# A change to a kernel

A Trainium2 kernel in raw Bass. Each change is traced through the code before it is run; then its result is given, and at the end why.

## The inputs

From the reference program:

~~~python
kernel_name = 'mk_prb_d1_jaxref_r4_e74d09'
~~~

The reference program's inputs, by name, type and shape:

~~~text
L0_attn_x: float32 [4, 2048, 256]
L0_attn_Wq: float32 [256, 256]
L0_attn_bq: float32 [256]
L0_attn_Wk: float32 [256, 256]
L0_attn_bk: float32 [256]
L0_attn_Wv: float32 [256, 256]
L0_attn_bv: float32 [256]
L0_attn_Wo: float32 [256, 256]
L0_attn_bo: float32 [256]
L0_ffn_k0: bool [512, 1024]
L0_ffn_k1: bool [1024, 1024]
L0_ffn_k2: bool [1024, 256]
L0_ffn_s0: float32 []
L0_ffn_s1: float32 []
L0_ffn_s2: float32 []
~~~

## The kernel

This version passes the check below. Parts that the changes do not touch are left out, as marked.

~~~python
from contextlib import ExitStack
import numpy as np
import concourse.bass as bass
from concourse import mybir
ALU = mybir.AluOpType
ACT = mybir.ActivationFunctionType
AX = mybir.AxisListType
F32 = mybir.dt.float32
F32R = mybir.dt.float32r
BF16 = mybir.dt.bfloat16
U8 = mybir.dt.uint8
I32 = mybir.dt.int32
P = 128
B, N, D, H = 4, 2048, 256, 16
DH = D // H
T = B * N
G = B * H
F = 1024
C = 512
NC = T // C
CB = N // C
TT = C // P
DT = D // P
FT = F // P
KT = N // P
PARTS = 2
AUG = 3 * DH
ROWS = AUG + PARTS
EPS = 1e-5
PART_BUFS = 4
FFN_WEIGHTS_AT = 4
COLUMNS = [CB // 2 * (r % 2) + r // 2 for r in range(CB)]
HALF = DH // 2
SCALE = 1.0 / float(np.sqrt(np.float32(D)))
SAFE = 40.0
THETA = 10000.0
HEADS = 4
PASSES = G // HEADS
STEPS = HEADS * KT
PBUF = 4
FFN_FROM = 2
PIECES = 4
SUMS = 2 * FT
FIRST, SECOND, THIRD = range(3)
GROUPS = (FT // 2, FT // 2, 1)
GROUPS_PER_PASS = sum(GROUPS)
BURSTS = (2, 1, 2, 2, 1) * 2
ROUNDS = [(KT * j + sum(BURSTS[:n]), BURSTS[n]) for j in range(HEADS) for n in range(len(BURSTS))]
PROJECT_AT = (3 * len(BURSTS) + 1, 3 * len(BURSTS) + 4)
VISITS_PER_ROUND = ((4, 2, 2), (3, 3, 2), (6, 5, 5))
K_LAST = FT - 2
def stage_parts(layer):
    if layer < THIRD:
        return [(0, k, low) for k in range((DT, FT)[layer]) for low in range(2)]
    return [(t, k, low) for ks in (range(K_LAST), range(K_LAST, FT)) for t in range(TT // 2) for k in ks for low in range(2)]
def visits():
    out = []
    for layer in (FIRST, SECOND, THIRD):
        parts = [(layer, group, stage, *part) for group in range(GROUPS[layer]) for stage in range(2) for part in stage_parts(layer)]
        while parts:
            for count in VISITS_PER_ROUND[layer]:
                out.append(parts[:count])
                parts = parts[count:]
    return out
def first_of(layer, stage, part):
    return part == stage_parts(layer)[0]
def last_of(layer, stage, part):
    return part == stage_parts(layer)[-1]
def rounds():
    left, out, ends = visits(), [], []
    for at, (first, count) in enumerate(ROUNDS):
        n = 3 if count == 2 else 0
        out.append(left[:n])
        ends.append([(layer, group) for visit in left[:n] for layer, group, stage, *part in visit
                     if stage == 1 and last_of(layer, stage, tuple(part))])
        left = left[n:]
    assert not left
    return out, ends
VISITS, ENDS = rounds()
def number_of(i, layer, group):
    return GROUPS_PER_PASS * i + sum(GROUPS[:layer]) + group
def ahead(b, r, n):
    return (b, r + n) if r + n < CB else (b + 1, r + n - CB)
def exists(last_batch, r, n):
    return not last_batch or r + n < CB
def prepare(nc, a, w, scratch):
    ctx = ExitStack()
    with ctx:
        def sb(name, shape, dt):
            return ctx.enter_context(nc.sbuf_tensor(name, shape, dt))
        def sem(name):
            return ctx.enter_context(nc.semaphore(name))
# ... lines 93 to 95 left out
        eps = sb("eps", [P, 1], F32)
        minus_one = sb("minus_one", [P, 1], F32)
        std = sb("std", [P, 2, TT], F32)
        rstd = sb("rstd", [P, 2, TT], F32)
        shift_ln = sb("shift_ln", [P, 2, TT], F32)
        xn = sb("xn", [P, 2, TT, D], F32)
        x_hi = sb("xn_hi", [P, 2, DT, C], F32R)
        x_lo = sb("xn_lo", [P, 2, DT, C], F32R)
        cos = sb("cos", [P, N], F32)
        sin = sb("sin", [P, N], F32)
        wqk = sb("wqk", [P, 2, DT, D], F32)
        wqk_hi = sb("wqk_hi", [P, 2, DT, 2, P], F32R)
        wqk_lo = sb("wqk_lo", [P, 2, DT, 2, P], F32R)
# ... lines 109 to 120 left out
        norms = sb("norms", [P, C], F32)
        v_sb = sb("v_sb", [P, 2, H, TT, DH], F32)
        k0 = sb("k0", [P, 2 * DT, F], U8)
        k1 = sb("k1", [P, FT, F], U8)
# ... lines 125 to 140 left out
        ps_t = ctx.enter_context(nc.psum_tensor("ps_t", [P, DT, C], F32))
        ps_p = ctx.enter_context(nc.psum_tensor("ps_p", [P, 2, 2, C], F32))
        ps_n = ctx.enter_context(nc.psum_tensor("ps_n", [2 * 32, C], F32))
        ps_v = ctx.enter_context(nc.psum_tensor("ps_v", [P, TT // 2, D], F32))
# ... lines 145 to 156 left out
        w_split = sem("w_split")
        signs_ready = sem("signs_ready")
        d0_ready = sem("d0_ready")
        xn_ready = sem("xn_ready")
        xn_turned = sem("xn_turned")
        x_high = sem("x_high")
        x_split = sem("x_split")
        x_stored = [sem(f"x_stored{u}") for u in range(2)]
        proj_ready = sem("proj_ready")
        square_ready = sem("square_ready")
        products_ready = sem("products_ready")
        v_done = sem("v_done")
        v_ready = sem("v_ready")
        v_stored = [sem(f"v_stored{u}") for u in range(2)]
        norm_done = sem("norm_done")
        norm_used = sem("norm_used")
# ... lines 173 to 182 left out
        zero_ready = sem("zero_ready")
        fill_ready = sem("fill_ready")
        fill_stored = sem("fill_stored")
        x_c = a["x"].rearrange("b (r t p) d -> (b r) p t d", p=P, t=TT)
        q_out = scratch["q"].rearrange("(a m) (b p) (r n) -> b m r p a n", m=2, p=P, n=C)
        k_out = scratch["k"].rearrange("(a m) (b p) (r n) -> b m r p a n", m=2, p=P, n=C)
        hi_out = scratch["xn_hi"].rearrange("c (k p) n -> c p k n", p=P)
        lo_out = scratch["xn_lo"].rearrange("c (k p) n -> c p k n", p=P)
        v_out = scratch["v"].rearrange("(b h) p (r t) d -> b r p h (t d)", b=B, r=CB)
        of_pairs = wqk[:].rearrange("p n k (m two) -> p n k m two", two=2)
        block = ctx.enter_context(nc.Block())
        def here(c):
            return slice((c % CB) * C, (c % CB + 1) * C)
        @block.sync
        def _(sp):
# ... lines 198 to 209 left out
            sp.dma_start(k1[:], a["k1"].rearrange("(k p) n -> p k n", p=P)).then_inc(ffn_loaded, 16)
            sp.dma_start(k2[:], a["k2"].rearrange("(k p) n -> p k n", p=P)).then_inc(ffn_loaded, 16)
            sp.wait_ge(zero_ready, 1)
            sp.dma_start(scratch["shift"][1], fill[:].bitcast(F32)).then_inc(fill_stored, 16)
            def store_x(c):
                u = c % 2
                sp.wait_ge(x_split, c + 1)
                sp.dma_start(hi_out[c], x_hi[:, u].bitcast(F32)).then_inc(x_stored[u], 16)
                sp.dma_start(lo_out[c], x_lo[:, u].bitcast(F32)).then_inc(x_stored[u], 16)
            def store_parts(n):
                b, r, j = n // (4 * CB), n // 4 % CB, n % 4
                u = n % PART_BUFS
                sp.wait_ge(parts_ready, n + 1)
                to = q_out[b, j, COLUMNS[r]] if j < 2 else k_out[b, j % 2, r]
                sp.dma_start(to, parts[:, u].bitcast(F32)).then_inc(parts_stored[u], 16)
            store_x(0)
            for c in range(NC):
                if c > 0:
                    store_parts(4 * c - 2)
                    store_parts(4 * c - 1)
                if c + 1 < NC:
                    store_x(c + 1)
                store_parts(4 * c)
                store_parts(4 * c + 1)
                sp.wait_ge(v_ready, 2 * c + 2)
                sp.dma_start(v_out[c // CB, c % CB], v_sb[:, c % 2].rearrange("p h t d -> p h (t d)")).then_inc(v_stored[c % 2], 16)
            store_parts(4 * NC - 2)
            store_parts(4 * NC - 1)
            sp.wait_ge(fill_ready, 2)
            sp.dma_start(scratch["shift"][0], fill[:].bitcast(F32)).then_inc(fill_stored, 16)
            sp.wait_ge(fill_stored, 32)
            for u in range(2):
                sp.wait_ge(x_stored[u], 32 * (NC // 2))
                sp.wait_ge(v_stored[u], 16 * (NC // 2))
            for u in range(PART_BUFS):
                sp.wait_ge(parts_stored[u], 16 * (4 * NC // PART_BUFS))
        @block.scalar
        def _(act):
            def load_x(c):
                act.dma_start(x_chunk[:, c % 2], x_c[c]).then_inc(chunk_loaded[c % 2], 16)
            def deviation(c):
                u = c % 2
                act.wait_ge(var_ready, c + 1)
                nc.scalar.activation(std[:, u], moments[:, u, :, 1], ACT.Sqrt, bias=eps[:, 0:1]).then_inc(std_ready, 1)
            def normalise(c):
                u = c % 2
                act.wait_ge(ln_ready, c + 1)
                if c >= 2:
                    act.wait_ge(xn_turned, c - 1)
                for t in range(TT):
                    last = nc.scalar.activation(xn[:, u, t], x_chunk[:, u, t], ACT.Identity,
                                                bias=shift_ln[:, u, t:t + 1], scale=rstd[:, u, t:t + 1])
                last.then_inc(xn_ready, 1)
                if c + 2 < NC:
                    act.wait_ge(xn_ready, c + 1)
                    load_x(c + 2)
            def high(c):
                u = c % 2
                act.wait_ge(xn_turned, c + 1)
                if c >= 2:
                    act.wait_ge(x_stored[u], 32 * (c // 2))
                nc.scalar.activation(x_hi[:, u].rearrange("p k n -> p (k n)"), ps_t[:].rearrange("p k n -> p (k n)"),
                                     ACT.Copy).then_inc(x_high, 1)
            def part(n):
                c, j, u = n // 4, n % 4, n % PART_BUFS
                act.wait_ge(turn_done, n + 1)
                if j == 0 and c >= 2:
                    act.wait_ge(norm_done, c - 1)
                nc.scalar.activation(square[:, c % 2, j], turned[:, n % 3], ACT.Square).then_inc(square_ready, 1)
                if n >= PART_BUFS:
                    act.wait_ge(parts_stored[u], 16 * (n // PART_BUFS))
                nc.scalar.activation(parts[:, u, 0], turned[:, n % 3], ACT.Copy).then_inc(part_high, 1)
            def values(c, half):
                u = c % 2
                act.wait_ge(v_done, 2 * c + half + 1)
                if c >= 2 and half == 0:
                    act.wait_ge(v_stored[u], 16 * (c // 2))
                t = slice(half * TT // 2, (half + 1) * TT // 2)
                nc.scalar.activation(v_sb[:, u, :, t].rearrange("p h t d -> p t h d"), ps_v[:].rearrange("p t (h d) -> p t h d", d=DH),
                                     ACT.Copy).then_inc(v_ready, 1)
            def ffn_weights(r):
                if r == 0:
                    act.wait_ge(d0_ready, 1)
                    act.wait_ge(signs_ready, 1)
                    act.wait_ge(ffn_loaded, 16 * 6)
                if r < DT:
                    nc.scalar.activation(w["w0"][:, r], d0[:, r], ACT.Copy, scale=sign[:, 0:1])
                nc.scalar.activation(w["w1"][:, r], k1[:, r], ACT.Identity, bias=sign_n[:, 1:2], scale=sign2[:, 1:2])
                nc.scalar.activation(w["w2"][:, r], k2[:, r], ACT.Identity, bias=minus_one[:, 0:1], scale=2.0)
            load_x(0)
            load_x(1)
            deviation(0)
            normalise(0)
            high(0)
            deviation(1)
            normalise(1)
            deviation(2)
            act.wait_ge(weights_loaded, 16 * 6)
            for c in range(NC):
                if c > 0:
                    part(4 * c - 2)
                    part(4 * c - 1)
                if c + 1 < NC:
                    high(c + 1)
                values(c, 0)
                part(4 * c)
                if c + 2 < NC:
                    normalise(c + 2)
                part(4 * c + 1)
                if c + 3 < NC:
                    deviation(c + 3)
                if FFN_WEIGHTS_AT <= c < FFN_WEIGHTS_AT + FT:
                    ffn_weights(c - FFN_WEIGHTS_AT)
                values(c, 1)
            part(4 * NC - 2)
            part(4 * NC - 1)
            act.wait_ge(bound2_ready, 1)
            nc.scalar.activation(bound[:], bound2[:], ACT.Sqrt).then_inc(bound_ready, 1)
        @block.tensor
        def _(pe):
            def turn(c):
                u = c % 2
                pe.wait_ge(xn_ready, c + 1)
                if c > 0:
                    pe.wait_ge(x_split, c)
                for t in range(TT):
                    for k in range(DT):
                        last = nc.tensor.transpose(ps_t[:, k, t * P:(t + 1) * P], xn[:, u, t, k * P:(k + 1) * P], ident[:])
                last.then_inc(xn_turned, 1)
            def project(n):
                c, of = n // 2, n % 2
                u = c % 2
                if n == 0:
                    pe.wait_ge(w_split, 1)
                if of == 0:
                    pe.wait_ge(x_split, c + 1)
                if n >= 2:
                    pe.wait_ge(products_ready, 2 * n - 2)
                for m in range(2):
                    for k in range(DT):
                        w_hi, w_lo = wqk_hi[:, of, k, m], wqk_lo[:, of, k, m]
                        to = ps_p[:, n % 2, m]
                        nc.tensor.matmul(to, w_hi, x_hi[:, u, k], start=(k == 0), stop=False)
                        nc.tensor.matmul(to, w_hi, x_lo[:, u, k], start=False, stop=False)
                        last = nc.tensor.matmul(to, w_lo, x_hi[:, u, k], start=False, stop=(k == DT - 1))
                last.then_inc(proj_ready, 1)
            def values(c, half):
                u = c % 2
                if 2 * c + half > 0:
                    pe.wait_ge(v_ready, 2 * c + half)
                for n in range(TT // 2):
                    t = half * TT // 2 + n
                    at = slice(t * P, (t + 1) * P)
                    for k in range(DT):
                        nc.tensor.matmul(ps_v[:, n], x_hi[:, u, k, at], wv_hi[:, k], start=(k == 0), stop=False)
                        nc.tensor.matmul(ps_v[:, n], x_hi[:, u, k, at], wv_lo[:, k], start=False, stop=False)
                        last = nc.tensor.matmul(ps_v[:, n], x_lo[:, u, k, at], wv_hi[:, k], start=False, stop=(k == DT - 1))
                last.then_inc(v_done, 1)
            def lengths(c):
                pe.wait_ge(square_ready, 4 * c + 4)
                if c == 0:
                    pe.wait_ge(consts_ready, 1)
                else:
                    pe.wait_ge(norm_used, c)
                for j in range(4):
                    rows = slice(32 * (j // 2), 32 * (j // 2 + 1))
                    last = nc.tensor.matmul(ps_n[rows], per_head[:], square[:, c % 2, j], start=(j % 2 == 0), stop=(j % 2 == 1))
                last.then_inc(norm_done, 1)
# ... lines 378 to 389 left out
            pe.wait_ge(worst_ready, 1)
            nc.tensor.transpose(ps_t[0:1, 0, 0:P], worst[:], ident[:]).then_inc(worst_turned, 1)
            pe.wait_ge(bound_ready, 1)
            nc.tensor.matmul(ps_t[0:G, 1, 0:1], ones[:], bound[:], start=True, stop=True).then_inc(bound_spread, 1)
        @block.gpsimd
        def _(pool):
            pool.wait_ge(weights_loaded, 16 * 6)
            pool.wait_ge(w_high, 1)
            for m in range(2):
                for n in range(2):
                    nc.gpsimd.tensor_tensor(wqk_lo[:, n, :, m], of_pairs[:, n, :, :, m], wqk_hi[:, n, :, m].bitcast(F32), ALU.subtract)
            nc.gpsimd.tensor_tensor(wv_lo[:], wv[:], wv_hi[:].bitcast(F32), ALU.subtract).then_inc(w_split, 1)
            def low(n):
                pool.wait_ge(part_high, n + 1)
                p = parts[:, n % PART_BUFS]
                nc.gpsimd.tensor_tensor(p[:, 1], turned[:, n % 3], p[:, 0].bitcast(F32), ALU.subtract).then_inc(parts_ready, 1)
            for n in range(4 * NC):
                u = n % 2
                pool.wait_ge(products_ready, n + 1)
                if n >= 3:
                    pool.wait_ge(parts_ready, n - 2)
                nc.gpsimd.tensor_tensor(turned[:, n % 3], by_cos[:, u], by_sin[:, u], ALU.add if n % 2 else ALU.subtract).then_inc(turn_done, 1)
                if n > 0:
                    low(n - 1)
            low(4 * NC - 1)
        @block.vector
        def _(dve):
            steps = [0]
            def done(ins, on=None):
                steps[0] += 1
                ins.then_inc(bound_step, 1)
                dve.wait_ge(bound_step, steps[0])
            def sums(c):
                u = c % 2
                dve.wait_ge(chunk_loaded[u], 16 * (c // 2 + 1))
                for t in range(TT):
                    last = nc.vector.bn_stats(stats[:, u, t], x_chunk[:, u, t])
                last.then_inc(stat_done, 1)
                dve.wait_ge(stat_done, c + 1)
                for t in range(TT):
                    last = nc.vector.bn_aggr(moments[:, u, t], stats[:, u, t])
                last.then_inc(var_ready, 1)
            def factors(c):
                u = c % 2
                dve.wait_ge(std_ready, c + 1)
                nc.vector.reciprocal(rstd[:, u], std[:, u]).then_inc(rstd_done, 1)
                dve.wait_ge(rstd_done, c + 1)
                nc.vector.scalar_tensor_tensor(out=shift_ln[:, u], in0=moments[:, u, :, 0], scalar=-1.0, in1=rstd[:, u],
                                               op0=ALU.mult, op1=ALU.mult).then_inc(ln_ready, 1)
            def products(n):
                c, pair, out, u = n // 4, n // 2, n % 2, n % 2
                if out == 0:
                    dve.wait_ge(proj_ready, pair + 1)
                if n >= 2:
                    dve.wait_ge(turn_done, n - 1)
                of = pair % 2
                nc.vector.scalar_tensor_tensor(out=by_cos[:, u], in0=ps_p[:, of, out], scalar=bqk[:, of, out:out + 1], in1=cos[:, here(c)],
                                               op0=ALU.add, op1=ALU.mult)
                nc.vector.scalar_tensor_tensor(out=by_sin[:, u], in0=ps_p[:, of, 1 - out], scalar=bqk[:, of, 1 - out:2 - out], in1=sin[:, here(c)],
                                               op0=ALU.add, op1=ALU.mult).then_inc(products_ready, 1)
            def low(c):
                u = c % 2
                dve.wait_ge(x_high, c + 1)
                nc.vector.tensor_tensor(x_lo[:, u].rearrange("p k n -> p (k n)"), ps_t[:].rearrange("p k n -> p (k n)"),
                                        x_hi[:, u].rearrange("p k n -> p (k n)").bitcast(F32), ALU.subtract).then_inc(x_split, 1)
            def keep_norms(c):
                dve.wait_ge(norm_done, c + 1)
                if c > 0:
                    dve.wait_ge(norm_used, c)
                nc.vector.tensor_tensor(norms[0:2 * 32], norms[0:2 * 32], ps_n[:], ALU.max).then_inc(norm_used, 1)
            def bound_scores():
                dve.wait_ge(norm_used, NC)
                nc.vector.tensor_reduce(worst[:], norms[:], AX.X, ALU.max).then_inc(worst_ready, 1)
                dve.wait_ge(worst_turned, 1)
                done(nc.vector.tensor_copy(worst_row[:], ps_t[0:1, 0, 0:P]))
                done(nc.vector.tensor_tensor(prod[:], worst_row[:, 0:32], worst_row[:, 32:2 * 32], ALU.mult))
                nc.vector.tensor_reduce(bound2[:], prod[:], AX.X, ALU.max).then_inc(bound2_ready, 1)
                dve.wait_ge(bound2_ready, 1)
                nc.vector.tensor_scalar(w["loose"][:], bound2[:], (SAFE / SCALE) ** 2, 0.0, ALU.is_le, ALU.is_equal).then_inc(fill_ready, 1)
            def spread_bound():
                dve.wait_ge(bound_spread, 1)
                done(nc.vector.tensor_scalar(bcol[:], ps_t[0:G, 1, 0:1], -1.0, None, ALU.mult))
                dve.wait_ge(fill_stored, 16)
                nc.vector.tensor_scalar(fill[:], fill[:].bitcast(F32), bcol[:, 0:1], None, ALU.add).then_inc(fill_ready, 1)
# ... lines 474 to 492 left out
            for c in range(NC):
# ... lines 494 to 505 left out
                if c == 1:
                    dve.wait_ge(ffn_loaded, 16 * 6)
                    nc.vector.tensor_tensor(d0[:], k0[:, 0:DT], k0[:, DT:2 * DT], ALU.subtract).then_inc(d0_ready, 1)
                    done(nc.vector.tensor_scalar(sign2[:], s_in[:], 0.0, 2.0, ALU.is_ge, ALU.mult))
                    done(nc.vector.tensor_scalar(sign[:], sign2[:], -1.0, None, ALU.add))
# ... lines 511 to 518 left out
def maxima(nc, w, scratch):
    ctx = ExitStack()
    with ctx:
        def sb(name, shape, dt):
            return ctx.enter_context(nc.sbuf_tensor(name, shape, dt))
        def sem(name):
            return ctx.enter_context(nc.semaphore(name))
# ... lines 526 to 529 left out
        ps = ctx.enter_context(nc.psum_tensor("ps_max", [P, 2, N], F32))
# ... lines 531 to 539 left out
        def _(sp):
            loose = sp.value_load(w["loose"][0:1, 0:1], min_val=0, max_val=1)
            with sp.If(loose > 0):
                with sp.Fori(0, G) as g:
                    sp.wait_ge(scores_ready, KT * g + KT)
                    k_head, q_head = heads_of(scratch)
                    sp.dma_start(k_rows[0:2 * DH, :].bitcast(F32), k_head[g]).then_inc(rows_loaded, 16)
                    sp.dma_start(k_rows[2 * DH:AUG, :].bitcast(F32), k_head[g, 0:2]).then_inc(rows_loaded, 16)
                    sp.dma_start(q_rows[0:DH, :].bitcast(F32), q_head[g, 0:2]).then_inc(rows_loaded, 16)
                    sp.dma_start(q_rows[DH:2 * DH, :].bitcast(F32), q_head[g, 0:2]).then_inc(rows_loaded, 16)
                    sp.dma_start(q_rows[2 * DH:AUG, :].bitcast(F32), q_head[g, 2:4]).then_inc(rows_loaded, 16)
                    sp.wait_ge(shift_ready, g + 1)
                    for n in range(PARTS):
# ... lines 553 to 555 left out
        def _(pe):
            loose = pe.value_load(w["loose"][0:1, 0:1], min_val=0, max_val=1)
            with pe.If(loose > 0):
                pe.sem_inc(scores_ready, KT)
                with pe.Fori(0, G) as g:
                    pe.wait_ge(rows_loaded, 16 * 5 * g + 16 * 5)
                    for t in range(KT):
                        pe.wait_ge(scores_used, KT * g + (t + 1))
                        for c in range(CB):
                            last = nc.tensor.matmul(ps[:, t % 2, c * C:(c + 1) * C], q_rows[:, t * P:(t + 1) * P],
                                                    k_rows[:, c * C:(c + 1) * C], start=True, stop=True)
                        last.then_inc(scores_ready, 1)
                pe.wait_ge(scores_used, KT * G + 2)
        @block.vector
        def _(dve):
            loose = dve.value_load(w["loose"][0:1, 0:1], min_val=0, max_val=1)
            with dve.If(loose > 0):
                dve.sem_inc(scores_used, 2)
                dve.sem_inc(shift_stored, 16 * PARTS)
                with dve.Fori(0, G) as g:
                    for t in range(KT):
                        dve.wait_ge(scores_ready, KT * g + (KT + t + 1))
                        nc.vector.tensor_reduce(least[:, t:t + 1], ps[:, t % 2], AX.X, ALU.max, negate=True).then_inc(scores_used, 1)
                    dve.wait_ge(scores_used, KT * g + (KT + 2))
                    dve.wait_ge(shift_stored, 16 * PARTS * g + 16 * PARTS)
                    nc.vector.tensor_copy(parts[:, 0], least[:]).then_inc(split_step, 1)
                    dve.wait_ge(split_step, g + 1)
                    nc.vector.tensor_tensor(parts[:, 1], least[:], parts[:, 0].bitcast(F32), ALU.subtract).then_inc(shift_ready, 1)
GROUP_ROWS = P // 2
LOADS = 2 * (2 + 4)
def heads_of(scratch):
    return (scratch[name].rearrange("am (g e) n -> g am e n", e=HALF) for name in ("k", "q"))
def load_rows(sp, scratch, g, q_rows, k_rows, loaded):
    k_head, q_head = heads_of(scratch)
    shift = scratch["shift"].rearrange("a g (w n) -> g w a n", w=2)
    q_flat = q_rows.rearrange("p h n -> p (h n)")
    for w in range(2):
        at = GROUP_ROWS * w
        here = slice(w * N // 2, (w + 1) * N // 2)
        sp.dma_start(k_rows[at:at + 2 * DH, :].bitcast(F32), k_head[g]).then_inc(loaded, 16)
        sp.dma_start(k_rows[at + 2 * DH:at + AUG, :].bitcast(F32), k_head[g, 0:2]).then_inc(loaded, 16)
        sp.dma_start(q_flat[at:at + DH].bitcast(F32), q_head[g, 0:2, :, here]).then_inc(loaded, 16)
        sp.dma_start(q_flat[at + DH:at + 2 * DH].bitcast(F32), q_head[g, 0:2, :, here]).then_inc(loaded, 16)
        sp.dma_start(q_flat[at + 2 * DH:at + AUG].bitcast(F32), q_head[g, 2:4, :, here]).then_inc(loaded, 16)
        sp.dma_start(q_flat[at + AUG:at + ROWS].bitcast(F32), shift[g, w]).then_inc(loaded, 16)
def attend(nc, a, w, scratch, out):
    ctx = ExitStack()
    with ctx:
        def sb(name, shape, dt):
            return ctx.enter_context(nc.sbuf_tensor(name, shape, dt))
        def sem(name):
            return ctx.enter_context(nc.semaphore(name))
        k_rows = sb("k_rows", [P, 2, N], F32R)
        q_rows = sb("q_rows", [P, 2, CB // 2, C], F32R)
        v_ones = sb("v_ones", [P, 2, KT, 2 * DH], F32)
# ... lines 611 to 614 left out
        xT_hi = sb("xT_hi", [P, DT, C], F32R)
        xT_lo = sb("xT_lo", [P, DT, C], F32R)
        h1_hi = sb("h1_hi", [P, FT, C], F32R)
        h1_lo = sb("h1_lo", [P, FT, C], F32R)
# ... lines 619 to 629 left out
        ps_s = ctx.enter_context(nc.psum_tensor("ps_s", [P, 2, 2, C], F32))
        ps_o = ctx.enter_context(nc.psum_tensor("ps_o", [P, C], F32))
        ps_f = ctx.enter_context(nc.psum_tensor("ps_f", [P, 2, C], F32))
        ps_y = ctx.enter_context(nc.psum_tensor("ps_y", [P, TT // 2, D], F32))
        rows_loaded = [sem(f"rows_loaded{u}") for u in range(2)]
        v_loaded = [sem(f"v_loaded{u}") for u in range(2)]
        consts_loaded = sem("out_consts_loaded")
        xT_loaded = sem("xT_loaded")
        x_loaded = sem("x_loaded")
        y_loaded = sem("y_loaded")
        last_loaded = [sem(f"last_loaded{r}") for r in range(CB)]
        bv_spread = sem("bv_spread")
        bias_made = sem("bias_made")
        bias_ready = sem("bias_ready")
        rows_set = sem("rows_set")
# ... lines 645 to 661 left out
        group_used = sem("group_used")
        rest_ready = sem("rest_ready")
        rest_stored = sem("rest_stored")
        y_stored = sem("y_stored")
        last_done = sem("last_done")
        last_ready = sem("last_ready")
        v_src = scratch["v"]
        out_rows = scratch["heads"].rearrange("(g d) n -> g d n", d=DH)
        hi_src, lo_src = (scratch[name].rearrange("c (k p) n -> c p k n", p=P) for name in ("xn_hi", "xn_lo"))
        x_src = a["x"].rearrange("b (r t p) d -> b r p t d", p=P, t=TT)
        rest_out = scratch["rest"].rearrange("(b r t p) d -> b r p t d", b=B, p=P, t=TT)
        heads_src = scratch["heads"].rearrange("(b k p) (r n) -> b r p k n", b=B, p=P, n=C)
        y_out = out.rearrange("b (r t p) d -> b r p t d", p=P, t=TT)
        block = ctx.enter_context(nc.Block())
        @block.sync
        def _(sp):
            def load_head(g, u):
                load_rows(sp, scratch, g, q_rows[:, u], k_rows[:, u], rows_loaded[u])
            def load_v(g, u):
                sp.dma_start(v_ones[:, u, :, 0:DH], v_src[g]).then_inc(v_loaded[u], 16)
            def load_x(i):
                sp.dma_start(xT_hi[:].bitcast(F32), hi_src[i]).then_inc(xT_loaded, 16)
                sp.dma_start(xT_lo[:].bitcast(F32), lo_src[i]).then_inc(xT_loaded, 16)
            def store_head(i, j):
                u = j % 2
                sp.wait_ge(heads_ready, HEADS * i + (j + 1))
                for c in range(CB):
                    sp.dma_start(out_rows[HEADS * i + j, :, c * C:(c + 1) * C], heads[32 * c:32 * c + DH, u]).then_inc(heads_stored[u], 16)
            def one_pass(b, r, last):
                i = CB * b + r
# ... lines 692 to 703 left out
                for j in range(HEADS):
                    u = j % 2
                    if not last or j < 2:
                        sp.wait_ge(scores_ready, 2 * STEPS * i + 2 * KT * (j + 1))
                        load_head(HEADS * i + (j + 2), u)
                        sp.wait_ge(pv_done, STEPS * i + (KT * (j + 1) + PBUF))
                        sp.sem_inc(turn_begun, 1)
                        load_v(HEADS * i + (j + 2), u)
# ... lines 712 to 747 left out
            for r in range(CB):
                sp.wait_ge(last_ready, TT * (r + 1))
                sp.dma_start(y_out[B - 1, r], last_y[:, r]).then_inc(y_stored, 16)
            sp.wait_ge(y_stored, 16 * (NC + 1))
        @block.scalar
        def _(act):
            def exponentials(i, s):
                for half in range(2):
                    act.wait_ge(scores_ready, 2 * STEPS * i + (2 * s + half + 1))
                    if half == 0:
                        act.wait_ge(pv_done, STEPS * i + (s + 1))
                    nc.scalar.activation(probs[:, s % PBUF, half * 2 * C:(half + 1) * 2 * C],
                                         ps_s[:, half].rearrange("p c n -> p (c n)"), ACT.Exp, scale=SCALE).then_inc(probs_ready, 1)
            for i in range(PASSES):
                for s in range(STEPS):
                    exponentials(i, s)
        @block.tensor
        def _(pe):
            def scores(i, s, half):
                j, t = s // KT, s % KT
                u = j % 2
                if t == 0 and half == 0:
                    pe.wait_ge(rows_loaded[u], 16 * LOADS * 2 * i + 16 * LOADS * (j // 2 + 1))
                pe.wait_ge(probs_ready, 2 * STEPS * i + (2 * s + half + 1))
                for w in range(2):
                    rows = slice(GROUP_ROWS * w, GROUP_ROWS * w + ROWS)
                    last = nc.tensor.matmul(ps_s[:, half, w], k_rows[rows, u, t * P:(t + 1) * P],
                                            q_rows[rows, u, half], start=True, stop=True)
                last.then_inc(scores_ready, 1)
            def weigh(i, s):
                j, t = s // KT, s % KT
                u = j % 2
                if t == 0 and s == 0:
                    pe.wait_ge(ones_set, 1)
                if t == 0:
                    pe.wait_ge(v_loaded[u], 32 * i + 16 * (j // 2 + 1))
                    pe.wait_ge(raw_ready, HEADS * i + (j + 2))
                pe.wait_ge(probs_ready, 2 * STEPS * i + (2 * s + 4))
                for c in range(CB):
                    last = nc.tensor.matmul(ps_o[32 * c:32 * c + 2 * DH], v_ones[:, u, t], probs[:, s % PBUF, c * C:(c + 1) * C],
                                            start=(t == 0), stop=(t == KT - 1))
                last.then_inc(pv_done, 1)
            def beside(i, layer, group, stage, t, k, low):
                number = number_of(i, layer, group)
                first, final = first_of(layer, stage, (t, k, low)), last_of(layer, stage, (t, k, low))
                if first and stage == 1:
                    pe.wait_ge(stage_done, number + 1)
                if first and stage == 0:
                    if layer == FIRST and group == 0:
                        pe.wait_ge(xT_loaded, 32 * (i + 1))
                    if number > 0:
                        pe.wait_ge(group_used, 2 * number - 1)
                if layer > FIRST and group == 0 and stage == 0 and t == 0 and low == 0:
                    if k == 0:
                        pe.wait_ge(part_ready, SUMS * i + FT * layer - 2)
                    elif k == K_LAST:
                        pe.wait_ge(part_ready, SUMS * i + FT * layer)
                for half in range(2):
                    if half == 1 and first and stage == 0 and number > 0:
                        pe.wait_ge(group_used, 2 * number)
                    rows = slice(GROUP_ROWS * half, GROUP_ROWS * (half + 1))
# ... lines 809 to 812 left out
                    else:
                        out = 2 * group + bank
                        to, on = ps_f[:, bank], slice(out * P, (out + 1) * P)
                        lhs = (w0, w1)[layer][rows, k, on]
                        rhs = ((xT_hi, xT_lo), (h1_hi, h1_lo))[layer][low][rows, k]
                    last = nc.tensor.matmul(to, lhs, rhs, start=first and stage == 0, stop=final and stage == 1)
                if final:
                    last.then_inc(stage_done if stage == 0 else group_done, 1)
            def project(i, half):
                number = 2 * (i - CB) + half
                pe.wait_ge(y_loaded, 32 * i - 32 * (CB - 1))
                if number == 0:
                    pe.wait_ge(bias_ready, 1)
                else:
                    pe.wait_ge(projected_used, number)
                for n in range(TT // 2):
                    t = TT // 2 * half + n
                    for k in range(DT):
                        last = nc.tensor.matmul(ps_y[:, n], headsT[:, k, t * P:(t + 1) * P], wo[:, k], start=(k == 0), stop=(k == DT - 1))
                last.then_inc(projected, 1)
# ... lines 833 to 871 left out
        def _(pool):
            nc.gpsimd.memset(v_ones[:, :, :, DH:2 * DH], 1.0).then_inc(ones_set, 1)
            pool.sem_inc(probs_ready, 2)
            pool.wait_ge(bias_ready, 1)
            def one_pass(i):
                for j in range(HEADS):
                    u = j % 2
                    if j == 0:
                        pool.wait_ge(x_loaded, 16 * i + 16)
                        for t in range(TT):
                            add = nc.gpsimd.tensor_tensor(rest[:, t], rest[:, t], bo[:], ALU.add)
                        add.then_inc(rest_ready, 1)
                    pool.wait_ge(sums_inverted, PIECES * HEADS * i + PIECES * (j + 1))
                    nc.gpsimd.tensor_tensor(heads[:, u], heads[:, u], sums[:, u], ALU.mult).then_inc(heads_ready, 1)
# ... lines 886 to 888 left out
        def _(dve):
            def finish(i, j):
                u = j % 2
                dve.wait_ge(heads_stored[u], 32 * CB * i + 16 * CB * (j // 2 + 1))
                dve.wait_ge(pv_done, STEPS * i + (KT * (j + 1) + PBUF))
                nc.vector.tensor_copy(heads[:, u], ps_o[:]).then_inc(raw_ready, 1)
                dve.wait_ge(raw_ready, HEADS * i + (j + 3))
                dve.sem_inc(tail_begun, 1)
                nc.vector.stream_shuffle(sums[:, u], heads[:, u], [DH] * 32).then_inc(sums_spread, 1)
            def invert(i, j, piece):
                at = sums[:, j % 2, piece * (C // PIECES):(piece + 1) * (C // PIECES)]
                dve.wait_ge(sums_spread, HEADS * i + (j + 1))
                nc.vector.reciprocal(at, at).then_inc(sums_inverted, 1)
            def take(i, layer, group):
                number = number_of(i, layer, group)
                done = SUMS * i + FT * layer + 2 * group
                dve.wait_ge(group_done, number + 1)
                if layer == THIRD:
                    dve.wait_ge(rest_ready, i + 1)
                    for bank in range(2):
                        to = rest[:, TT // 2 * bank:TT // 2 * (bank + 1)].rearrange("p t d -> p (t d)")
                        nc.vector.scalar_tensor_tensor(out=to, in0=ps_f[:, bank], scalar=w["scale"][:, 0:1], in1=to,
                                                       op0=ALU.mult, op1=ALU.add).then_inc(group_used, 1)
                    return
                if done > 0:
                    dve.wait_ge(part_ready, done)
                for bank in range(2):
                    nc.vector.tensor_copy(raw[:, bank], ps_f[:, bank]).then_inc(group_used, 1)
            def split(i, layer, group, bank):
                n = 2 * group + bank
                done = SUMS * i + FT * layer + n
                hi, lo = ((h1_hi, h1_lo), (h2_hi, h2_lo))[layer]
                hi, lo = hi[:, n], lo[:, n]
                dve.wait_ge(group_used, 2 * number_of(i, layer, group) + bank + 1)
                nc.vector.tensor_scalar(hi, raw[:, bank], 0.0, None, ALU.max).then_inc(high_ready, 1)
                dve.wait_ge(high_ready, done + 1)
                nc.vector.scalar_tensor_tensor(out=lo, in0=raw[:, bank], scalar=0.0, in1=hi.bitcast(F32),
                                               op0=ALU.max, op1=ALU.subtract).then_inc(part_ready, 1)
            def take_projected(i, half):
                dve.wait_ge(y_loaded, 32 * i - 32 * (CB - 1))
                dve.wait_ge(projected, 2 * (i - CB) + half + 1)
                pair = y[:, TT // 2 * half:TT // 2 * (half + 1)].rearrange("p t d -> p (t d)")
                nc.vector.tensor_tensor(pair, ps_y[:].rearrange("p t d -> p (t d)"), pair, ALU.add).then_inc(projected_used, 1)
            def one_pass(i, projects, last=False):
                for n, (first, count) in enumerate(ROUNDS):
                    j, ended = first // KT, first + count
                    for layer, group in ENDS[n]:
                        take(i, layer, group)
                    if ended % KT == 0:
                        finish(i, j)
                    for layer, group in ENDS[n]:
                        if layer < THIRD:
                            split(i, layer, group, 0)
                            split(i, layer, group, 1)
                    if projects and n in PROJECT_AT:
                        take_projected(i, PROJECT_AT.index(n))
                    piece = n % (len(ROUNDS) // HEADS)
                    if HEADS * i + j > 0 and piece < PIECES:
                        invert(*((i, j - 1) if j > 0 else (i - 1, HEADS - 1)), piece)
            nc.vector.memset(k_rows[:].bitcast(F32), 1.0).then_inc(rows_set, 1)
            dve.sem_inc(raw_ready, 2)
            dve.wait_ge(consts_loaded, 48)
            for k in range(DT):
                last = nc.vector.tensor_copy(bv_wide[:, k], bv[:, k:k + 1].broadcast_to([P, P]))
            last.then_inc(bv_spread, 1)
            dve.wait_ge(bias_made, 1)
            nc.vector.tensor_tensor(bo[:], bo[:], ps_y[:, 0], ALU.add).then_inc(bias_ready, 1)
            for i in range(PASSES):
                one_pass(i, i >= CB, last=i == PASSES - 1)
            for piece in range(PIECES):
                invert(PASSES - 1, HEADS - 1, piece)
            for r in range(CB):
# ... lines 961 to 964 left out
def layer(nc, a, out):
    def dram(name, shape, dt):
        return nc.dram_tensor(name, shape, dt, kind="Internal").ap()
    scratch = {
        "q": dram("q_parts", [2 * PARTS, G * HALF, N], F32),
        "k": dram("k_parts", [2 * PARTS, G * HALF, N], F32),
        "v": dram("v_heads", [G, P, KT, DH], F32),
        "xn_hi": dram("xn_hi_d", [NC, D, C], F32),
        "xn_lo": dram("xn_lo_d", [NC, D, C], F32),
        "shift": dram("row_shift", [PARTS, G, N], F32),
        "heads": dram("heads_t", [G * DH, N], F32),
        "rest": dram("rest_sum_d", [T, D], F32),
    }
    with ExitStack() as ctx:
        w = {
            "w0": ctx.enter_context(nc.sbuf_tensor("ffn_w0", [P, DT, F], F32R)),
            "w1": ctx.enter_context(nc.sbuf_tensor("ffn_w1", [P, FT, F], F32R)),
            "w2": ctx.enter_context(nc.sbuf_tensor("ffn_w2", [P, FT, D], F32R)),
            "scale": ctx.enter_context(nc.sbuf_tensor("ffn_scale", [P, 1], F32)),
            "loose": ctx.enter_context(nc.sbuf_tensor("loose", [1, 1], I32)),
        }
        prepare(nc, a, w, scratch)
        maxima(nc, w, scratch)
        attend(nc, a, w, scratch, out)
def tables():
    inv = np.float32(1.0) / np.float32(THETA) ** (np.arange(0, DH, 2, dtype=np.float32) / np.float32(DH))
    angle = np.arange(N, dtype=np.float32)[None, :] * inv.astype(np.float32)[:, None]
    half = P // H
    cos, sin = (np.tile(of(angle), (P // half, 1)).astype(np.float32) for of in (np.cos, np.sin))
    same = (np.arange(P)[:, None] // half == np.arange(32)[None, :] // (32 // H)).astype(np.float32)
    return {"cos": cos, "sin": sin, "ident": np.eye(P, dtype=np.float32), "per_head": same}
INPUTS = {"x": "L0_attn_x", "Wq": "L0_attn_Wq", "bq": "L0_attn_bq", "Wk": "L0_attn_Wk", "bk": "L0_attn_bk", "Wv": "L0_attn_Wv",
          "bv": "L0_attn_bv", "Wo": "L0_attn_Wo", "bo": "L0_attn_bo", "k0": "L0_ffn_k0", "k1": "L0_ffn_k1", "k2": "L0_ffn_k2",
          "s0": "L0_ffn_s0", "s1": "L0_ffn_s1", "s2": "L0_ffn_s2"}
def kernel(**inputs):
# ... lines 1000 to 1010 left out
    for name, x in arrays.items():
        args[name[3:]] = nc.dram_tensor(name, x.shape, mybir.dt.from_np(x.dtype), kind="ExternalInput").ap()
    out = nc.dram_tensor("out_y", (B, N, D), F32, kind="ExternalOutput").ap()
# ... lines 1014 to 1017 left out
~~~

## The check

Each version is built for the chip and then run in the instruction-level simulator with its race detector on. The run must end, and the outputs must be finite and agree with the reference within bounds. A version can fail by a data race, a semaphore race, a deadlock, NaN or inf, wrong values, a read of memory that it has not written, or a refusal by the build. The simulator fills memory that was never written with NaN and refuses most reads of bytes that still belong to an earlier tile. The race detector takes semaphore waits and drains, with what follows from them, as order. Queue order serves between TensorE's matmuls and transposes, except in the row-tile case below; on another engine it does not order a compute instruction's write after an earlier compute instruction's read, whatever the distance. It also counts as data races, when nothing orders them, two engines on one PSUM bank and 32-partition quadrant, reads included; two matmuls from different row tiles of one tiling mode into one bank and quadrant; and two Pool instructions in which different Q7 cores both read or both write the same 16 partitions, the cores being counted from each operand's start partition. A wait on an engine's compute instruction covers its earlier compute instructions. Most reads of SBUF or PSUM bytes last written under another tensor's name are refused, padding included.

## Change 1, to the kernel above

~~~diff
--- before.py
+++ after.py
@@ -47,6 +47,7 @@
 BURSTS = (2, 1, 2, 2, 1) * 2
 ROUNDS = [(KT * j + sum(BURSTS[:n]), BURSTS[n]) for j in range(HEADS) for n in range(len(BURSTS))]
 PROJECT_AT = (3 * len(BURSTS) + 1, 3 * len(BURSTS) + 4)
+SPLIT_AT = 2 * len(BURSTS) + 4
 VISITS_PER_ROUND = ((4, 2, 2), (3, 3, 2), (6, 5, 5))
 K_LAST = FT - 2
 def stage_parts(layer):
@@ -99,6 +100,7 @@
         rstd = sb("rstd", [P, 2, TT], F32)
         shift_ln = sb("shift_ln", [P, 2, TT], F32)
         xn = sb("xn", [P, 2, TT, D], F32)
+        x_t = sb("xn_t", [P, 2, DT, C], F32)
         x_hi = sb("xn_hi", [P, 2, DT, C], F32R)
         x_lo = sb("xn_lo", [P, 2, DT, C], F32R)
         cos = sb("cos", [P, N], F32)
@@ -160,6 +162,7 @@
         xn_ready = sem("xn_ready")
         xn_turned = sem("xn_turned")
         x_high = sem("x_high")
+        x_copied = sem("x_copied")
         x_split = sem("x_split")
         x_stored = [sem(f"x_stored{u}") for u in range(2)]
         proj_ready = sem("proj_ready")
@@ -186,9 +189,6 @@
         x_c = a["x"].rearrange("b (r t p) d -> (b r) p t d", p=P, t=TT)
         q_out = scratch["q"].rearrange("(a m) (b p) (r n) -> b m r p a n", m=2, p=P, n=C)
         k_out = scratch["k"].rearrange("(a m) (b p) (r n) -> b m r p a n", m=2, p=P, n=C)
-        hi_out = scratch["xn_hi"].rearrange("c (k p) n -> c p k n", p=P)
-        lo_out = scratch["xn_lo"].rearrange("c (k p) n -> c p k n", p=P)
-        v_out = scratch["v"].rearrange("(b h) p (r t) d -> b r p h (t d)", b=B, r=CB)
         of_pairs = wqk[:].rearrange("p n k (m two) -> p n k m two", two=2)
         block = ctx.enter_context(nc.Block())
         def here(c):
@@ -213,9 +213,8 @@
             sp.dma_start(scratch["shift"][1], fill[:].bitcast(F32)).then_inc(fill_stored, 16)
             def store_x(c):
                 u = c % 2
-                sp.wait_ge(x_split, c + 1)
-                sp.dma_start(hi_out[c], x_hi[:, u].bitcast(F32)).then_inc(x_stored[u], 16)
-                sp.dma_start(lo_out[c], x_lo[:, u].bitcast(F32)).then_inc(x_stored[u], 16)
+                sp.wait_ge(x_copied, c + 1)
+                sp.dma_start(scratch["xn"][c], x_t[:, u].rearrange("p k n -> p (k n)")).then_inc(x_stored[u], 16)
             def store_parts(n):
                 b, r, j = n // (4 * CB), n // 4 % CB, n % 4
                 u = n % PART_BUFS
@@ -232,14 +231,14 @@
                 store_parts(4 * c)
                 store_parts(4 * c + 1)
                 sp.wait_ge(v_ready, 2 * c + 2)
-                sp.dma_start(v_out[c // CB, c % CB], v_sb[:, c % 2].rearrange("p h t d -> p h (t d)")).then_inc(v_stored[c % 2], 16)
+                sp.dma_start(scratch["v"][c], v_sb[:, c % 2].rearrange("p h t d -> p (h t d)")).then_inc(v_stored[c % 2], 16)
             store_parts(4 * NC - 2)
             store_parts(4 * NC - 1)
             sp.wait_ge(fill_ready, 2)
             sp.dma_start(scratch["shift"][0], fill[:].bitcast(F32)).then_inc(fill_stored, 16)
             sp.wait_ge(fill_stored, 32)
             for u in range(2):
-                sp.wait_ge(x_stored[u], 32 * (NC // 2))
+                sp.wait_ge(x_stored[u], 16 * (NC // 2))
                 sp.wait_ge(v_stored[u], 16 * (NC // 2))
             for u in range(PART_BUFS):
                 sp.wait_ge(parts_stored[u], 16 * (4 * NC // PART_BUFS))
@@ -266,10 +265,14 @@
             def high(c):
                 u = c % 2
                 act.wait_ge(xn_turned, c + 1)
-                if c >= 2:
-                    act.wait_ge(x_stored[u], 32 * (c // 2))
                 nc.scalar.activation(x_hi[:, u].rearrange("p k n -> p (k n)"), ps_t[:].rearrange("p k n -> p (k n)"),
                                      ACT.Copy).then_inc(x_high, 1)
+            def copy_x(c):
+                u = c % 2
+                if c >= 2:
+                    act.wait_ge(x_stored[u], 16 * (c // 2))
+                nc.scalar.activation(x_t[:, u].rearrange("p k n -> p (k n)"), ps_t[:].rearrange("p k n -> p (k n)"),
+                                     ACT.Copy).then_inc(x_copied, 1)
             def part(n):
                 c, j, u = n // 4, n % 4, n % PART_BUFS
                 act.wait_ge(turn_done, n + 1)
@@ -301,6 +304,7 @@
             deviation(0)
             normalise(0)
             high(0)
+            copy_x(0)
             deviation(1)
             normalise(1)
             deviation(2)
@@ -311,6 +315,7 @@
                     part(4 * c - 1)
                 if c + 1 < NC:
                     high(c + 1)
+                    copy_x(c + 1)
                 values(c, 0)
                 part(4 * c)
                 if c + 2 < NC:
@@ -332,6 +337,7 @@
                 pe.wait_ge(xn_ready, c + 1)
                 if c > 0:
                     pe.wait_ge(x_split, c)
+                    pe.wait_ge(x_copied, c)
                 for t in range(TT):
                     for k in range(DT):
                         last = nc.tensor.transpose(ps_t[:, k, t * P:(t + 1) * P], xn[:, u, t, k * P:(k + 1) * P], ident[:])
@@ -635,6 +641,8 @@
         v_loaded = [sem(f"v_loaded{u}") for u in range(2)]
         consts_loaded = sem("out_consts_loaded")
         xT_loaded = sem("xT_loaded")
+        xT_high = sem("xT_high")
+        xT_split = sem("xT_split")
         x_loaded = sem("x_loaded")
         y_loaded = sem("y_loaded")
         last_loaded = [sem(f"last_loaded{r}") for r in range(CB)]
@@ -665,9 +673,8 @@
         y_stored = sem("y_stored")
         last_done = sem("last_done")
         last_ready = sem("last_ready")
-        v_src = scratch["v"]
+        v_src = scratch["v"].rearrange("c p (h t d) -> c p h t d", h=H, t=TT)
         out_rows = scratch["heads"].rearrange("(g d) n -> g d n", d=DH)
-        hi_src, lo_src = (scratch[name].rearrange("c (k p) n -> c p k n", p=P) for name in ("xn_hi", "xn_lo"))
         x_src = a["x"].rearrange("b (r t p) d -> b r p t d", p=P, t=TT)
         rest_out = scratch["rest"].rearrange("(b r t p) d -> b r p t d", b=B, p=P, t=TT)
         heads_src = scratch["heads"].rearrange("(b k p) (r n) -> b r p k n", b=B, p=P, n=C)
@@ -678,10 +685,10 @@
             def load_head(g, u):
                 load_rows(sp, scratch, g, q_rows[:, u], k_rows[:, u], rows_loaded[u])
             def load_v(g, u):
-                sp.dma_start(v_ones[:, u, :, 0:DH], v_src[g]).then_inc(v_loaded[u], 16)
+                for r in range(CB):
+                    sp.dma_start(v_ones[:, u, r * TT:(r + 1) * TT, 0:DH], v_src[CB * (g // H) + r, :, g % H]).then_inc(v_loaded[u], 16)
             def load_x(i):
-                sp.dma_start(xT_hi[:].bitcast(F32), hi_src[i]).then_inc(xT_loaded, 16)
-                sp.dma_start(xT_lo[:].bitcast(F32), lo_src[i]).then_inc(xT_loaded, 16)
+                sp.dma_start(xT_lo[:].bitcast(F32).rearrange("p k n -> p (k n)"), scratch["xn"][i]).then_inc(xT_loaded, 16)
             def store_head(i, j):
                 u = j % 2
                 sp.wait_ge(heads_ready, HEADS * i + (j + 1))
@@ -780,7 +787,7 @@
                 if t == 0 and s == 0:
                     pe.wait_ge(ones_set, 1)
                 if t == 0:
-                    pe.wait_ge(v_loaded[u], 32 * i + 16 * (j // 2 + 1))
+                    pe.wait_ge(v_loaded[u], 16 * CB * 2 * i + 16 * CB * (j // 2 + 1))
                     pe.wait_ge(raw_ready, HEADS * i + (j + 2))
                 pe.wait_ge(probs_ready, 2 * STEPS * i + (2 * s + 4))
                 for c in range(CB):
@@ -794,7 +801,7 @@
                     pe.wait_ge(stage_done, number + 1)
                 if first and stage == 0:
                     if layer == FIRST and group == 0:
-                        pe.wait_ge(xT_loaded, 32 * (i + 1))
+                        pe.wait_ge(xT_split, i + 1)
                     if number > 0:
                         pe.wait_ge(group_used, 2 * number - 1)
                 if layer > FIRST and group == 0 and stage == 0 and t == 0 and low == 0:
@@ -899,6 +906,11 @@
                 at = sums[:, j % 2, piece * (C // PIECES):(piece + 1) * (C // PIECES)]
                 dve.wait_ge(sums_spread, HEADS * i + (j + 1))
                 nc.vector.reciprocal(at, at).then_inc(sums_inverted, 1)
+            def split_x(i):
+                dve.wait_ge(xT_loaded, 16 * (i + 1))
+                nc.vector.tensor_copy(xT_hi[:], xT_lo[:].bitcast(F32)).then_inc(xT_high, 1)
+                dve.wait_ge(xT_high, i + 1)
+                nc.vector.tensor_tensor(xT_lo[:], xT_lo[:].bitcast(F32), xT_hi[:].bitcast(F32), ALU.subtract).then_inc(xT_split, 1)
             def take(i, layer, group):
                 number = number_of(i, layer, group)
                 done = SUMS * i + FT * layer + 2 * group
@@ -942,6 +954,8 @@
                             split(i, layer, group, 1)
                     if projects and n in PROJECT_AT:
                         take_projected(i, PROJECT_AT.index(n))
+                    if n == SPLIT_AT and not last:
+                        split_x(i + 1)
                     piece = n % (len(ROUNDS) // HEADS)
                     if HEADS * i + j > 0 and piece < PIECES:
                         invert(*((i, j - 1) if j > 0 else (i - 1, HEADS - 1)), piece)
@@ -951,6 +965,7 @@
             for k in range(DT):
                 last = nc.vector.tensor_copy(bv_wide[:, k], bv[:, k:k + 1].broadcast_to([P, P]))
             last.then_inc(bv_spread, 1)
+            split_x(0)
             dve.wait_ge(bias_made, 1)
             nc.vector.tensor_tensor(bo[:], bo[:], ps_y[:, 0], ALU.add).then_inc(bias_ready, 1)
             for i in range(PASSES):
@@ -968,9 +983,8 @@
     scratch = {
         "q": dram("q_parts", [2 * PARTS, G * HALF, N], F32),
         "k": dram("k_parts", [2 * PARTS, G * HALF, N], F32),
-        "v": dram("v_heads", [G, P, KT, DH], F32),
-        "xn_hi": dram("xn_hi_d", [NC, D, C], F32),
-        "xn_lo": dram("xn_lo_d", [NC, D, C], F32),
+        "v": dram("v_heads", [NC, P, H * TT * DH], F32),
+        "xn": dram("xn_d", [NC, P, DT * C], F32),
         "shift": dram("row_shift", [PARTS, G, N], F32),
         "heads": dram("heads_t", [G * DH, N], F32),
         "rest": dram("rest_sum_d", [T, D], F32),
~~~

### Trace

1. Hunks in order.
- `SPLIT_AT = 2 * len(BURSTS) + 4`: a new constant, 24.
- `x_t`: a new F32 SBUF tensor `[P, 2, DT, C]`, 2·2·512·4 = 8192 bytes per partition. `x_copied`: a new semaphore.
- `hi_out`, `lo_out`, `v_out` removed. `store_x` makes one DMA of `x_t[:, u]` into `scratch["xn"][c]`, and `v` is stored per chunk, contiguous. Final `x_stored` total is 16·(NC//2).
- `high` loses its `x_stored` wait. `copy_x` reads `ps_t` on ScalarE and writes `x_t`. It is called right after each `high`.
- `turn` also waits `x_copied`.
- `attend`: `xT_high` and `xT_split` added, `v_src` reshaped, `load_v` becomes CB DMAs, `load_x` becomes one DMA into `xT_lo`, and the `v_loaded` and `xT` waits in PE change.
- `split_x` on VectorE, called at round 24 for i+1 and once for 0 at the start.
- DRAM shapes of `v` and `xn` change.

2. Constants: T = 8192, C = 512, NC = 16, CB = 4, TT = 4, DT = 2, KT = 16, HEADS = 4, PASSES = 16. ROUNDS has 40 entries, 10 per head, so n = 24 lies in j = 2.

3. Does removing the `x_stored` wait from `high` expose `x_hi[u]`? SP no longer reads `x_hi` or `x_lo`. The remaining readers of chunk c-1, whose slot `high(c+1)` overwrites, are PE and VectorE. In the ACT loop at trip c, `part(4 * c - 1)` came earlier. It waits `turn_done` 4c, which rests on product 4c-1 and hence on `proj_ready` 2c, meaning both projections of chunk c-1. `values(c - 1, 1)` waited `v_done` 2c, meaning both halves of its values. The VectorE read in `low(c-1)` precedes `x_split` c, which `turn(c)` waited before `xn_turned`. Closed for c = 1, 7 and 14.

4. Is `x_t` reused safely? `copy_x(2)` waits `x_stored[0]` at 16, which is the one DMA of chunk 0. `copy_x(14)` waits 16·7 = 112, which is the DMAs of chunks 0 to 12. SP waits `x_copied` at c+1 before its DMA. At the end each slot reaches 16·8 = 128. Closed by `act.wait_ge(x_stored[u], 16 * (c // 2))`.

5. Who else is on `ps_t` while `copy_x` reads it? `ps_t` is `[P, DT, C]` F32, so two banks of 2 KiB over four quadrants. Three accesses follow a `turn`:
- `high(c)` on ScalarE: reads both banks and increments `x_high`.
- `low(c)` on VectorE: `dve.wait_ge(x_high, c + 1)`, then `tensor_tensor` reads both banks.
- `copy_x(c)` on ScalarE: reads both banks, waiting only on `x_stored[u]` when c >= 2.

In the passing version `high` and `low` are kept apart by `x_high`. Now ScalarE goes straight from `high(c)` to `copy_x(c)`, while the completion of `high(c)` also releases `low(c)`.

6. Does any wait put `low(c)` before `copy_x(c)`? `copy_x(0)` has no wait at all. `copy_x(2)` waits the store of chunk 0, which is older than `low(2)`. No `x_split` wait stands on ScalarE. So that direction is absent.

7. Does any wait put `copy_x(c)` before `low(c)`? `low` itself waits only `x_high`, incremented by the instruction in front of `copy_x`. An earlier VectorE wait on a later ScalarE instruction would serve. The VectorE loop lines (474 to 492, 494 to 505) are left out, but the candidates can be weighed. For chunk 0, `factors(1)` waits `std_ready` 2, and `deviation(1)` follows `copy_x(0)`, so a `factors(1)` placed before `low(0)` would order that trip.

8. Later trips: for chunk c+1 the ScalarE instructions after `copy_x(c + 1)` that signal towards VectorE are `part(4c)` onward and `deviation(c + 3)`. The last one for chunk 15 (c = 14) has no deviation, since 17 is not below 16. By way of Pool, `products(n)` waits `turn_done` n-1, whose Pool instruction n-2 waits `parts_ready` n-4, resting on `part(n-5)`. Reaching `part(56)` needs `products(61)`, which belongs to chunk 15 and needs `x_split` 16 itself, hence `low(15)`. So products cannot come first.

9. The other route at c = 14 is `keep_norms(14)`: `norm_done` 15 rests on `square_ready` 60, so on `part(59)`, which follows `copy_x(15)`. It would order them only if VectorE held `low(15)` until all of chunk 14's products and norms were done. The placement of `high(c + 1)` before `part(4 * c)` and `store_x(c + 1)` before `store_parts(4 * c)` points to an early `low`. The unseen lines were not edited to add a wait on `x_copied`.

10. Does the pair count? The Trainium skill's PSUM page says ScalarE and VectorE reading one bank and quadrant at once collide, reads against reads included. The check counts it as a data race. The new wait `pe.wait_ge(x_copied, c)` in `turn` only protects ScalarE's reads from the next transposes. Finding: an unordered ACT/DVE access pair on both banks of `ps_t`.

11. `xn` round trip: `x_t[:, u]` stored as `[P, DT*C]` and loaded into `xT_lo` in the same order. `split_x` copies it to `xT_hi` as rounded F32R, waits `xT_high`, then subtracts in place on exactly the same elements. Inputs are both on partition 0. Values agree with the earlier split.

12. `split_x(i+1)` overwrites `xT_hi` while PE may read it? It waits `xT_loaded` 16(i+2), and the DMA into `xT_lo` has its own guard in the left-out part of SP's `one_pass`. Its exact point is not printed, so neither deadlock nor order is settled there. PE's `xT_split` at i+1 covers the new data.

13. `v`: stored `[p, h, t, d]` for chunk c. `v_src[CB * (g // H) + r, :, g % H]` gives `[p, t, d]`, landing in tiles r·4 to r·4+3. `v_loaded[u]` rises by 64 per load, two loads per u per pass: 128·i + 64·(j//2+1) matches the wait, which needs every increment due by then. Closed.

14. Space: 8 KiB are added in `prepare`, and the full total cannot be formed with lines left out.

15. Forecast: the `ps_t` read in `copy_x(c)` against `low(c)` is the fault met first, in the first phase of the kernel. It does not hang on data. The residual doubt is the unprinted VectorE order, plus space and the guard on `load_x`. A data race on PSUM banks is expected.

Verdict before the run: it fails with a data race (chance of passing: 8 in 100).

### Result

The version failed with a data race.

~~~text
PsumBankConflict: PSUM bank conflict (core 0): DVE READ(ps_t) and the earlier Activation READ(ps_t) both use PSUM bank 0, partitions 0-31, and nothing orders them: the earlier instruction is Activation instruction #10 and engine DVE is only synchronized with Activation instructions through #9.
Prior Instruction I-287 : ACT Activation out=[dt.float32@xn_t_set:[[2048, 128], [1, 1024]]] in=[dt.float32@ps_t_set:[[1024, 128], [1, 1024]], 0, 1, 0] func=ActivationFunctionType.Copy  update:S[x_copied]++1
Current Instruction I-2335 : DVE TensorTensor wait:S[x_high]>=1 out=[dt.float32r@xn_lo_set:[[2048, 128], [1, 1024]]] in=[dt.float32@ps_t_set:[[1024, 128], [1, 1024]], dt.float32@xn_hi_set:[[2048, 128], [1, 1024]]] op=AluOpType.subtract  update:S[x_split]++1
~~~

## Trying a fix

Step 10 found this fault. Activation #10, I-287, updates `x_copied` and is `copy_x(0)`. I-2335 waits `x_high` at 1 and is `low(0)`. VectorE is synchronized only through #9, `high(0)`. A wait on `x_copied` in `low` orders both bank reads.

~~~diff
--- before.py
+++ after.py
@@ -457,4 +457,5 @@
                 u = c % 2
                 dve.wait_ge(x_high, c + 1)
+                dve.wait_ge(x_copied, c + 1)
                 nc.vector.tensor_tensor(x_lo[:, u].rearrange("p k n -> p (k n)"), ps_t[:].rearrange("p k n -> p (k n)"),
                                         x_hi[:, u].rearrange("p k n -> p (k n)").bitcast(F32), ALU.subtract).then_inc(x_split, 1)
~~~

`low(c)` now follows both ScalarE reads of `ps_t` for its chunk, and `turn(c + 1)` already follows all three. No cycle appears in the printed lines: `copy_x(c)` needs only the store of chunk c-2, which SP issues without needing `low(c)`. The build got as far as simulation, so space looks settled. What remains is the unprinted point of `load_x` against `split_x` at round 24, where a deadlock or a second race could still show. Chance of passing: 86 in 100.

The patched version passed the check.

The run confirms that the added wait closes the race and that no second fault stops the check; the patched version was not run on a chip. It cures the fault and gives up the overlap of `low(c)` with `copy_x(c)`. A wait on `x_split` for `c + 1` in `copy_x(c)` would also order the two reads; it was not run, and whether it is free of deadlock depends on the left-out VectorE order. The forecast's "needs only the store of chunk c-2" is not exact: `copy_x(c)` also queues behind the `xn_turned` wait in `high(c)`, and that closes no cycle.

## Why change 1 failed

The deciding rule is on the Trainium skill's PSUM page: two engines may not use one bank and quadrant at once, reads included. Before the change `high` was ScalarE's only read in this handover, so its signal kept the engines apart. The page measured ScalarE reads against VectorE reads as a collision in every execute, mostly with wrong data, so wrong data is likely on a chip too; not run.

The trace in hindsight. The forecast before the first run was right, and steps 5 to 7 and 10 decided it. One printed number in step 8 is off. Before its instruction n-2, Pool has already run `low(n - 4)`, which waits for `part(n - 4)`, so `products(60)` already lies behind `part(56)`, not only `products(61)`. `products(60)` also belongs to chunk 15 and needs `low(15)`, so that step's conclusion on products stands.

Step 8's list, "`part(4c)` onward and `deviation(c + 3)`", is incomplete: `values(c, 0)` also follows `copy_x(c + 1)`, and `v_ready` reaches PE. Whether that orders VectorE depends on left-out PE order. For c + 4 below NC, `normalise(c + 2)` follows it too and issues `load_x(c + 4)`, for which `sums(c + 4)` on VectorE waits; whether that comes before `low(c + 1)` depends on the left-out VectorE order.

Steps 7 to 9 rested on left-out VectorE order, and step 9 guessed an early `low` from the placement of other calls. The message settles chunk 0, where no `factors(1)` wait intervened; the failing run did not reach `low` of a later chunk. The pass of the patched version settles the open doubts over space in step 14 and the `load_x` guard in step 12 for the simulator.

To carry over. When a change adds a second read of a PSUM tile behind a first on one engine, check that the other engine's access waits for the last of them, or that the second read waits for the other engine's access. A semaphore raised by the first read no longer separates the two engines.
